# A change to a kernel

A Trainium2 kernel in raw Bass. Each change is traced through the code before it is run; then its result is given, and at the end why.

## The inputs

From the reference program:

~~~python
kernel_name = 'mk_audio_tower_d1_tok_audfeat512_r4_ec619f'
~~~

The reference program's inputs, by name, type and shape:

~~~text
x: float32 [32, 125, 64]
L0_tok_kernel: float32 [9, 64, 128]
L0_tok_bias: float32 [128]
L0_attn_Wk: float32 [128, 128]
L0_attn_bk: float32 [128]
L0_attn_Wv: float32 [128, 128]
L0_attn_bv: float32 [128]
L0_attn_Wq: float32 [128, 128]
L0_attn_bq: float32 [128]
L0_attn_Wo: float32 [128, 128]
L0_attn_bo: float32 [128]
L0_ffn_gate_w: float32 [8, 128]
L0_ffn_base_w1: float32 [8, 256, 128]
L0_ffn_spline_w1: float32 [8, 256, 128, 8]
L0_ffn_scaler_w1: float32 [8, 256, 128]
L0_ffn_base_w2: float32 [8, 256, 128]
L0_ffn_spline_w2: float32 [8, 256, 128, 8]
L0_ffn_scaler_w2: float32 [8, 256, 128]
L0_ffn_base_w3: float32 [8, 128, 256]
L0_ffn_spline_w3: float32 [8, 128, 256, 8]
L0_ffn_scaler_w3: float32 [8, 128, 256]
~~~

## The kernel

This version passes the check below. Parts that the changes do not touch are left out, as marked.

~~~python
from contextlib import ExitStack
import numpy as np
import concourse.bass as bass
from concourse import mybir
from concourse.alu_op_type import AluOpType as ALU
ACT = mybir.ActivationFunctionType
AX = mybir.AxisListType
F32 = mybir.dt.float32
I32 = mybir.dt.int32
U32 = mybir.dt.uint32
B, L, C = 32, 125, 64
K, D = 9, 128
S = L - K + 1
TOK = B * S
NE, TOPK, FF = 8, 2, 256
NB = 8
KC = NB + 1
NBLK = 6
BLK = KC * D
RAW = BLK + D
GB = 4
NG = B // GB
GT = GB * S
TAPS2 = (K + 1) // 2
TS = 128
NT = (TOK * TOPK + NE * (TS - 1)) // TS
REG = TOK + TS
RW = D + 2
WPG = NE * NBLK // NG
EPS_LN = 1e-5
EPS_TOK = 1e-7
LAM_HALF = 1.0 / (1.0 + EPS_TOK)
H_GRID = 2.0 / 5
ROOT3 = 3.0 ** 0.5
# ... lines 35 to 41 stand in the diff
    _at += _n
NCONST = _at
def constants():
    c = np.zeros((D, NCONST), np.float32)
    def put(name, a):
        c[:a.shape[0], _cols[name][0]:_cols[name][1]] = a
    put("ident", np.eye(D))
    s, t = np.arange(S)[:, None], np.arange(S)[None, :]
    put("decay", np.where(t > s, 0.1 * 0.9 ** np.maximum(t - 1 - s, 0), 0.0))
# ... lines 51 to 57 stand in the diff
    put("half", np.full((D, GB), 0.5))
    put("minushalf", np.full((D, GB), -0.5))
    put("region", np.tile(np.arange(NE) * REG, (D, 1)))
    return c
def audio_tower(nc, x2, wconv, wattn, battn, wgate, wraw, consts, out):
    with ExitStack() as ctx:
        groups_memory = ExitStack()
        held_by = [ctx]
        def sb(name, shape, dt=F32):
            return held_by[0].enter_context(nc.sbuf_tensor(name, shape, dt))
        def ps(name, shape):
            return ctx.enter_context(nc.psum_tensor(name, shape, F32))
        def sem(name):
            return ctx.enter_context(nc.semaphore(name))
        w_scaled = nc.dram_tensor("w_scaled", (NE * NBLK, D, BLK), F32).ap()
        routed = nc.dram_tensor("routed", (NE * REG + TS, RW), F32).ap()
        cst = sb("cst", [D, NCONST])
        def const(name, rows=D):
            return cst[0:rows, _cols[name][0]:_cols[name][1]]
        wc = sb("wc", [D, TAPS2 * D])
# ... lines 78 to 86 stand in the diff
        nt_f = sb("nt_f", [D, NE])
        end_a = sb("end_a", [D, NE])
        end_b = sb("end_b", [D, NE])
        first = sb("first", [D, NE])
# ... lines 91 to 128 left out
        ve2 = [sb(f"ve2{p}", [S, GB]) for p in range(2)]
        rstd2 = [sb(f"rstd2{p}", [S, GB]) for p in range(2)]
        rows = [sb(f"rows{p}", [S, GB, TOPK, RW]) for p in range(2)]
        x2T = [sb(f"x2T{p}", [D, GT]) for p in range(2)]
# ... lines 133 to 151 stand in the diff
        xr = [sb(f"xr{p}", [TS, D]) for p in range(2)]
        tag = [sb(f"tag{p}", [TS, 2]) for p in range(2)]
        u_in = [sb(f"u_in{p}", [D, TS]) for p in range(2)]
        th_in = sb("th_in", [D, TS])
        feat_in = [sb(f"feat_in{p}", [D, KC, TS]) for p in range(2)]
        dist_in = sb("dist_in", [D, NB, TS])
        z_in = sb("z_in", [D, NB, TS])
        a2_in = sb("a2_in", [D, NB, TS])
        z2_in = sb("z2_in", [D, NB, TS])
        u_mid = sb("u_mid", [D, 2, TS])
        th_mid = sb("th_mid", [D, 2, TS])
        feat_mid = [sb(f"feat_mid{p}", [D, KC, 2, TS]) for p in range(2)]
        dist_mid = sb("dist_mid", [D, NB, 2, TS])
        m_mid = sb("m_mid", [D, NB, 2, TS])
        a2_mid = sb("a2_mid", [D, NB, 2, TS])
        z2_mid = sb("z2_mid", [D, NB, 2, TS])
        g2 = sb("g2", [D, 2, TS])
        ye = [sb(f"ye{p}", [TS, D]) for p in range(2)]
# ... lines 170 to 183 left out
        place_ps = bank[6][:, 64:64 + (GB + 1) * NE].rearrange("p (b n) -> p b n", b=GB + 1)
        hid_ps = [[bank[2 * p + i][:, 0:2 * TS].rearrange("p (k n) -> p k n", k=2) for i in range(2)]
                  for p in range(2)]
        y_ps = [bank[4 + p][:, 0:D] for p in range(2)]
        xT_ps = [bank[6 + p][:, 0:TS] for p in range(2)]
        n_ld = sem("params_loaded")
        s = {n: sem(n) for n in (
            "x_squared", "sq_pairs", "sq_quads", "window_sums", "wsq_ready", "wnorm_ready",
            "wnorm_eps", "winv_ready", "wscale_ready", "conv_done", "tanh_done", "y_biased", "h_ready",
            "hb_ready", "stats1", "aggr1", "var1", "rstd1_ready", "xn_ready", "xnT_done", "xnT_ready",
# ... lines 194 to 203 stand in the diff
            "u_mid_ready", "dist_mid_ready", "m_mid_ready", "th_mid_ready", "a2_mid_ready", "z2_mid_ready",
            "x_mid_ready", "y_mid_ready", "silu_mid_ready", "feat_mid_ready", "half_used", "ye_ready", "out_added", "pool_goes_on")}
        x_loaded = [sem(f"x_loaded{p}") for p in range(2)]
        h2_stored = [sem(f"h2_stored{p}") for p in range(2)]
# ... lines 208 to 215 stand in the diff
        def nth(n, p, each=1):
            return 8 * each * (n - p + 2)
        NPARAM = 5
        def held(eng):
            eng.wait_ge(n_ld, 16 * NPARAM)
        def sp_group(sp, g, p):
            if due(g - 1):
                sp.wait_ge(s["conv_done"], g - 1)
            if due(g - 1):
# ... lines 225 to 254 stand in the diff
                pe.wait_ge(s["wsq_ready"], g)
            for b in range(GB):
                pe.matmul(wsq_ps[:, b:b + 1], xq4[p][:, b * L:b * L + S], const("ones")[:, 0:1],
                          start=True, stop=False)
                mm = pe.matmul(wsq_ps[:, b:b + 1], xq[p][0:C, b * L + K - 1:b * L + K - 1 + S],
                               const("ones")[0:C, 0:1], start=False, stop=True)
            mm.then_inc(s["window_sums"], 1)
        def pe_conv(pe, g, p, b):
            if b == 0:
                pe.wait_ge(x_loaded[p], nth(g, p))
                if due(g - 1):
                    pe.wait_ge(s["tanh_done"], g - 1)
            for j in range(TAPS2):
                n = D if j < TAPS2 - 1 else C
                mm = pe.matmul(conv_ps[p][:, b, :], xs[p][0:n, b * L + 2 * j:b * L + 2 * j + S],
                               wc[0:n, j * D:(j + 1) * D], start=(j == 0), stop=(j == TAPS2 - 1))
            if b == GB - 1:
                mm.then_inc(s["conv_done"], 1)
        def pe_xnT(pe, g, p):
            pe.wait_ge(s["xn_ready"], g + 1)
            if due(g):
                pe.wait_ge(s["am_ready"], g)
            for b in range(GB):
                mm = pe.transpose(xnT_ps[:, b * S:(b + 1) * S], xn[p][:, b, :], const("ident", S)[:, 0:S])
            mm.then_inc(s["xnT_done"], 1)
# ... lines 280 to 310 left out
                mm = pe.matmul(o_ps[:, b, :], memT[p][:, b * S:(b + 1) * S], wa[:, 3 * D:4 * D],
                               start=True, stop=True)
            mm.then_inc(s["o_done"], 1)
# ... lines 314 to 322 stand in the diff
            mm.then_inc(s["x2T_done"], 1)
        def pe_logits(pe, g, p):
            pe.wait_ge(s["x2T_ready"], g + 1)
            for b in range(GB):
# ... lines 327 to 334 stand in the diff
            act.wait_ge(x_loaded[p], nth(g, p))
            if due(g - 1):
                act.wait_ge(s["window_sums"], g - 1)
# ... lines 338 to 365 left out
        def act_x2(act, g, p):
            act.wait_ge(s["x2_ready"], g + 1)
            if due(nth(g - 2, p, GB * TOPK)):
                act.wait_ge(rows_sent[p], nth(g - 2, p, GB * TOPK))
# ... lines 370 to 376 left out
        def act_e2(act, g, p):
            act.wait_ge(s["dlg_ready"], g + 1)
            if due(g - 1):
                act.wait_ge(s["gate2_ready"], g - 1)
            nc.scalar.activation(e2[p][:], dlg[p][:], ACT.Exp).then_inc(s["e2_ready"], 1)
        def pool_sq(pool, g, p):
# ... lines 383 to 386 left out
            pool.tensor_tensor(xq2[p][:, 0:w2], xq[p][:, 0:w2], xq[p][:, 2:w2 + 2], ALU.add
# ... lines 388 to 391 left out
            pool.tensor_tensor(xq4[p][:, 0:w4], xq2[p][:, 0:w4], xq2[p][:, 4:w4 + 4], ALU.add
                               ).then_inc(s["sq_quads"], 1)
        def pool_wnorm(pool, g, p):
# ... lines 395 to 397 left out
            pool.tensor_tensor(wnorm[p][:], wsq[p][:], const("half", S), ALU.pow).then_inc(s["wnorm_ready"], 1)
        def pool_bias(pool, g, p):
            pool.wait_ge(s["tanh_done"], g + 1)
            yb = const("b_tok", S).unsqueeze(1).broadcast_to([S, GB, D])
            pool.tensor_tensor(y[p][:], y[p][:], yb, ALU.add).then_inc(s["y_biased"], 1)
        def pool_rstd1(pool, g, p):
# ... lines 404 to 406 left out
            pool.tensor_tensor(rstd1[p][:], ve1[p][:], const("minushalf", S), ALU.pow
                               ).then_inc(s["rstd1_ready"], 1)
        def pool_hb(pool, g, p):
# ... lines 410 to 412 left out
            ob = const("b_o", S).unsqueeze(1).broadcast_to([S, GB, D])
            pool.tensor_tensor(hb[p][:], h[p][:], ob, ALU.add).then_inc(s["hb_ready"], 1)
        def pool_rstd2(pool, g, p):
            pool.wait_ge(s["var2"], g + 1)
            if due(g - 1):
                pool.wait_ge(s["x2_ready"], g - 1)
# ... lines 419 to 431 stand in the diff
                    pool.indirect_dma_start(routed, bass.IndirectOffsetOnAxis(pos[p][:, i:i + 1], 0),
                                            rows[p][:, b, k, :], None).then_inc(rows_sent[p], 16)
        def dve_wsq(dve, g, p):
            dve.wait_ge(s["window_sums"], g + 1)
            if due(g - 1):
                dve.wait_ge(s["wnorm_ready"], g - 1)
            nc.vector.tensor_scalar(wsq[p][:], wsq_ps, 0.0, None, ALU.max).then_inc(s["wsq_ready"], 1)
        def dve_wscale(dve, g, p):
            dve.wait_ge(s["wnorm_ready"], g + 1)
            nc.vector.tensor_scalar(wnorm_e[p][:], wnorm[p][:], EPS_TOK, None, ALU.add
                                    ).then_inc(s["wnorm_eps"], 1)
            dve.wait_ge(s["wnorm_eps"], g + 1)
            nc.vector.reciprocal(winv[p][:], wnorm_e[p][:]).then_inc(s["winv_ready"], 1)
            dve.wait_ge(s["winv_ready"], g + 1)
            if due(g - 1):
                dve.wait_ge(s["tanh_done"], g - 1)
            nc.vector.tensor_scalar(wscale[p][:], winv[p][:], 1.0, LAM_HALF, ALU.min, ALU.mult
                                    ).then_inc(s["wscale_ready"], 1)
        def dve_ln(dve, g, p, src, st, mv, ve, stats, aggr, var):
# ... lines 451 to 453 left out
            held(dve)
# ... lines 455 to 459 left out
            nc.vector.tensor_scalar(ve[p][:], mv[p][:, :, 1], EPS_LN, None, ALU.add).then_inc(s[var], 1)
        def dve_h(dve, g, p):
            dve.wait_ge(s["y_biased"], g + 1)
            if due(g - 1):
                dve.wait_ge(s["hb_ready"], g - 1)
            nc.vector.tensor_scalar(h[p][:], y[p][:], 0.0, None, ALU.max).then_inc(s["h_ready"], 1)
            dve.wait_ge(s["h_ready"], g + 1)
            if due(g - 1):
                dve.wait_ge(s["rstd1_ready"], g - 1)
            dve_ln(dve, g, p, h, st1, mv1, ve1, "stats1", "aggr1", "var1")
        def dve_xn(dve, g, p):
# ... lines 471 to 473 left out
            for b in range(GB):
                i = nc.vector.tensor_scalar(xn[p][:, b, :], h[p][:, b, :], mv1[p][:, b, 0:1],
                                            rstd1[p][:, b:b + 1], ALU.subtract, ALU.mult)
            i.then_inc(s["xn_ready"], 1)
        def dve_v(dve, g, p):
            dve.wait_ge(s["qkv_done"], g + 1)
            if due(g - 1):
                dve.wait_ge(s["mem_done"], g - 1)
            nc.vector.tensor_tensor(v[p][:], v_ps, const("b_v", S).unsqueeze(1).broadcast_to([S, GB, D]),
                                    ALU.add).then_inc(s["v_ready"], 1)
        def dve_am(dve, g, p):
# ... lines 485 to 487 left out
            nc.vector.tensor_tensor(am[p][:], at_ps, const("decay", S).unsqueeze(1).broadcast_to([S, GB, S]),
                                    ALU.mult).then_inc(s["am_ready"], 1)
        def dve_h2(dve, g, p):
            dve.wait_ge(s["o_done"], g + 1)
            dve.wait_ge(s["hb_ready"], g + 1)
            if due(nth(g - 2, p)):
                dve.wait_ge(h2_stored[p], nth(g - 2, p))
            nc.vector.tensor_tensor(h2[p][:], o_ps, hb[p][:], ALU.add).then_inc(s["h2_ready"], 1)
# ... lines 496 to 499 left out
        def dve_x2(dve, g, p):
            dve.wait_ge(s["rstd2_ready"], g + 1)
            if due(nth(g - 2, p, GB * TOPK)):
                dve.wait_ge(rows_sent[p], nth(g - 2, p, GB * TOPK))
            if due(g - 1):
                dve.wait_ge(s["x2T_done"], g - 1)
            for b in range(GB):
                i = nc.vector.tensor_scalar(rows[p][:, b, 0, 0:D], h2[p][:, b, :], mv2[p][:, b, 0:1],
                                            rstd2[p][:, b:b + 1], ALU.subtract, ALU.mult)
            i.then_inc(s["x2_ready"], 1)
            ids = rows[p][:].bitcast(I32)[:, :, :, D + 1]
            tok = cst[0:S, bass.ds(_cols["token"][0] + g * GB, GB)]
# ... lines 512 to 556 stand in the diff
            dve.wait_ge(s["e21_ready"], g + 1)
            nc.vector.reciprocal(rows[p][:, :, 0, D], e21[p][:]).then_inc(s["gate1_ready"], 1)
# ... lines 559 to 588 stand in the diff
            engine_step(1, 1, 0, None)
            engine_step(0, 2, 1, 0)
            engine_step(1, 3, 2, 1)
# ... lines 592 to 598 left out
        def _(sp):
            sp.dma_start(cst[:], consts).then_inc(n_ld, 16)
            sp.dma_start(wc[:], wconv).then_inc(n_ld, 16)
            sp.dma_start(wa[:], wattn).then_inc(n_ld, 16)
            sp.dma_start(ba[:], battn).then_inc(n_ld, 16)
            sp.dma_start(wg[:], wgate).then_inc(n_ld, 16)
            def step(par, g1, g2_, g3):
# ... lines 606 to 624 stand in the diff
                r = sp.value_load(tile_row[0:1, bass.ds(t, 1)], min_val=0, max_val=NE * REG)
                sp.dma_start(xr[p][:], routed[bass.ds(r, TS), 0:D]).then_inc(row_loaded[p], 16)
            def load_block(k, blk, new):
                src = w_scaled[bass.ds(blk + k, 1)].rearrange("o p c -> (o p) c")
                dst = wb[k][:].rearrange("p c o -> p (c o)")
                if new is None:
                    sp.dma_start(dst, src).then_inc(blk_loaded[k], 16)
                else:
                    sp.dma_start(dst, src, cond=(new > 0)).then_inc(blk_loaded[k], 16)
# ... lines 634 to 644 stand in the diff
                    sp.wait_ge(s["hidden_done"], 4 * (t - 1) + k + 1)
                    load_block(k, blk, new)
            def last_blocks(t):
                blk, new = tile_info(t)
                for k in range(4, NBLK):
                    sp.wait_ge(s["half_used"], 2 * (t - 1) + k - 3)
                    load_block(k, blk, new)
            load_rows(2, 0)
            for t in range(1, 4):
                load_rows(t + 2, t % 2)
                first_blocks(t)
            with sp.Fori(2, NT // 2 - 1) as j:
                for p in range(2):
                    load_rows(j * 2 + p + 2, p)
# ... lines 659 to 666 left out
            for k in range(NBLK):
                sp.wait_ge(blk_loaded[k], 16 * NT)
            for p in range(2):
                sp.wait_ge(h2_stored[p], nth(NG - 2 + p, p))
        @block.tensor
        def _(pe):
# ... lines 673 to 684 stand in the diff
                    pe_conv(pe, g1, par, 2)
                if g3 is not None:
                    pe_x2T(pe, g3, par)
                if g2_ is not None:
                    pe_scores(pe, g2_, 1 - par)
                if g3 is not None:
                    pe_logits(pe, g3, par)
                if g1 is not None:
                    pe_conv(pe, g1, par, 3)
                if g2_ is not None:
                    pe_mem(pe, g2_, 1 - par)
                    pe_o(pe, g2_, 1 - par)
                if g3 is not None:
                    pe_places(pe, g3, par)
            steps(step, pe)
            def turn_x(t, p):
                pe.wait_ge(row_loaded[p], nth(t, p))
                if due(t - 1):
                    pe.wait_ge(s["u_in_ready"], t - 1)
                pe.transpose(xT_ps[p], xr[p][:], const("ident")).then_inc(s["xT_done"], 1)
# ... lines 705 to 744 left out
        def _(act):
            act.wait_ge(n_ld, 16 * NPARAM)
            def step(par, g1, g2_, g3):
                if g1 is not None:
                    act_square(act, g1, par)
                if g2_ is not None:
                    act_xnT(act, g2_, 1 - par)
                if g3 is not None:
                    act_x2T(act, g3, par)
                if g2_ is not None:
                    act_qk(act, g2_, 1 - par)
                if g3 is not None:
                    act_x2(act, g3, par)
                    act_e2(act, g3, par)
                if g1 is not None:
                    act_tanh(act, g1, par)
                if g2_ is not None:
                    act_memT(act, g2_, 1 - par)
# ... lines 763 to 768 left out
            def distances(u, dist):
                for i in range(NB):
# ... lines 771 to 813 left out
            def gated(t, p):
                act.wait_ge(s["half_used"], 2 * t + 2)
                act.wait_ge(tag_loaded[p], nth(t, p))
# ... lines 817 to 820 left out
            def tile_step(t, p):
# ... lines 822 to 827 left out
                if not isinstance(t, int) or t + 2 < NT:
# ... lines 829 to 852 left out
        def _(pool):
            pool.wait_ge(n_ld, 16 * NPARAM)
            def step(par, g1, g2_, g3):
                if g1 is not None:
                    pool_sq(pool, g1, par)
# ... lines 858 to 871 stand in the diff
            pool.dma_start(routed[NE * REG:NE * REG + TS], padrow[:]).then_inc(s["pad_sent"], 16)
            pool.dma_start(out[TOK:TOK + TS], padrow[:, 0:D]).then_inc(s["dump_zeroed"], 16)
            pool.wait_ge(s["dump_zeroed"], 16)
            for p in range(2):
                pool.wait_ge(h2_stored[p], nth(NG - 2 + p, p))
            def add(t, p):
# ... lines 878 to 880 left out
                pool.sem_inc(s["pool_goes_on"], 1)
                pool.indirect_dma_start(out, bass.IndirectOffsetOnAxis(tag[p][:, 1:2].bitcast(I32), 0),
                                        ye[p][:], None, compute_op=ALU.add).then_inc(s["out_added"], 16)
            def load_tags(t, p):
                r = pool.value_load(tile_row[0:1, bass.ds(t, 1)], min_val=0, max_val=NE * REG)
                if due(t - 1):
                    pool.wait_ge(s["out_added"], 16 * (t - 1))
                pool.sem_inc(s["pool_goes_on"], 1)
                pool.dma_start(tag[p][:], routed[bass.ds(r, TS), D:RW]).then_inc(tag_loaded[p], 16)
            for i in range(2):
                pool.wait_ge(rows_sent[i], nth(NG - 2 + i, i, GB * TOPK))
            pool.wait_ge(s["pad_sent"], 16 * (NE + 1))
            pool.wait_ge(s["tables_ready"], 1)
            load_tags(0, 0)
            load_tags(1, 1)
            add(0, 0)
            load_tags(2, 0)
            add(1, 1)
            load_tags(3, 1)
            with pool.Fori(1, NT // 2 - 1) as j:
                for p in range(2):
                    add(j * 2 + p, p)
                    load_tags(j * 2 + p + 2, p)
            add(NT - 2, 0)
            add(NT - 1, 1)
            pool.wait_ge(s["out_added"], 16 * NT)
# ... lines 907 to 956 stand in the diff
            a, b = end_a, end_b
            for d in (1, 2, 4):
                link(nc.vector.tensor_copy(b[:, 0:d], a[:, 0:d]))
                link(nc.vector.tensor_tensor(b[:, d:NE], a[:, d:NE], a[:, 0:NE - d], ALU.add))
                a, b = b, a
            end = a
            link(nc.vector.tensor_tensor(first[:], end[:], nt_f[:], ALU.subtract))
            link(nc.vector.scalar_tensor_tensor(base[:, 0:NE], first[:], -float(TS), const("region"),
                                                ALU.mult, ALU.add))
            tiles = const("tile", 1)
            n1 = NT + 1
            link(nc.vector.tensor_tensor(past[:], tiles.unsqueeze(2).broadcast_to([1, n1, NE]),
                                         end[0:1].unsqueeze(1).broadcast_to([1, n1, NE]), ALU.is_ge))
            link(nc.vector.tensor_reduce(past_n[:], past[:], AX.X, ALU.add))
            link(nc.vector.tensor_tensor(is_e[:], expert9[:].unsqueeze(1).broadcast_to([1, n1, NE + 1]),
                                         past_n[:].unsqueeze(2).broadcast_to([1, n1, NE + 1]), ALU.is_equal))
            link(nc.vector.tensor_tensor(rs_e[:], is_e[:], base[0:1].unsqueeze(1).broadcast_to([1, n1, NE + 1]),
                                         ALU.mult))
            link(nc.vector.scalar_tensor_tensor(rs_e[:, :, NE], tiles, -float(TS), is_e[:, :, NE],
                                                ALU.mult, ALU.mult))
            link(nc.vector.scalar_tensor_tensor(rs_e[:, :, NE], is_e[:, :, NE], float(NE * REG),
                                                rs_e[:, :, NE], ALU.mult, ALU.add))
            link(nc.vector.tensor_reduce(rs_f[:], rs_e[:], AX.X, ALU.add))
            link(nc.vector.scalar_tensor_tensor(rs_f[:], tiles, float(TS), rs_f[:], ALU.mult, ALU.add))
            link(nc.vector.tensor_copy(tile_row[:], rs_f[:]))
            link(nc.vector.tensor_scalar(eidx[:], past_n[:], float(NE - 1), float(NBLK), ALU.min, ALU.mult))
            link(nc.vector.tensor_copy(tile_blk[:], eidx[:]))
            link(nc.vector.memset(tile_new[:, 0:1], 1))
            nc.vector.tensor_tensor(tile_new[:, 1:n1], eidx[:, 1:n1], eidx[:, 0:n1 - 1], ALU.not_equal
                                    ).then_inc(s["tables_ready"], 1)
            def silu(th, u, feat):
                return nc.vector.scalar_tensor_tensor(feat, th, 1.0, u, ALU.add, ALU.mult)
            def finish_in(t, p):
# ... lines 990 to 992 left out
                silu(th_in[:], u_in[p][:], feat_in[p][:, NB]).then_inc(s["silu_in_ready"], 1)
                dve.wait_ge(s["a2_in_ready"], t + 1)
                nc.vector.tensor_tensor(a2_in[:], a2_in[:], z_in[:], ALU.mult).then_inc(s["x_in_ready"], 1)
                dve.wait_ge(s["z2_in_ready"], t + 1)
                nc.vector.tensor_tensor(z2_in[:], z2_in[:], z_in[:], ALU.mult).then_inc(s["y_in_ready"], 1)
                dve.wait_ge(s["x_in_ready"], t + 1)
                dve.wait_ge(s["y_in_ready"], t + 1)
                nc.vector.scalar_tensor_tensor(feat_in[p][:, 0:NB], a2_in[:], 4.0, z2_in[:], ALU.subtract,
                                               ALU.min, reverse0=True).then_inc(s["feat_in_ready"], 1)
            def product(t, p):
# ... lines 1003 to 1005 left out
                nc.vector.tensor_tensor(u_mid[:], hid_ps[p][0], g2[:], ALU.mult).then_inc(s["u_mid_ready"], 1)
            def cut_mid(t, p):
                dve.wait_ge(s["dist_mid_ready"], t + 1)
                nc.vector.tensor_scalar(m_mid[:], dist_mid[:], 2.0, 2.0, ALU.min, ALU.subtract
# ... lines 1010 to 1013 left out
                silu(th_mid[:], u_mid[:], feat_mid[p][:, NB]).then_inc(s["silu_mid_ready"], 1)
            def finish_mid(t, p):
                dve.wait_ge(s["a2_mid_ready"], t + 1)
                nc.vector.tensor_tensor(a2_mid[:], a2_mid[:], m_mid[:], ALU.mult).then_inc(s["x_mid_ready"], 1)
                dve.wait_ge(s["z2_mid_ready"], t + 1)
                nc.vector.tensor_tensor(z2_mid[:], z2_mid[:], m_mid[:], ALU.mult).then_inc(s["y_mid_ready"], 1)
                dve.wait_ge(s["x_mid_ready"], t + 1)
                dve.wait_ge(s["y_mid_ready"], t + 1)
                nc.vector.scalar_tensor_tensor(feat_mid[p][:, 0:NB], a2_mid[:], -4.0, z2_mid[:], ALU.subtract,
                                               ALU.max, reverse0=True).then_inc(s["feat_mid_ready"], 1)
            def tile_step(t, p):
                if not isinstance(t, int) or t + 1 < NT:
# ... lines 1026 to 1044 left out
def kernel(x, L0_tok_kernel, L0_tok_bias, L0_attn_Wk, L0_attn_bk, L0_attn_Wv, L0_attn_bv, L0_attn_Wq, L0_attn_bq,
# ... lines 1046 to 1050 left out
    xt = np.asarray(x).transpose(2, 0, 1).reshape(C, B * L)
    x2 = np.zeros((2 * C, B * L), xt.dtype)
    x2[:C] = xt
    x2[C:, :-1] = xt[:, 1:]
    taps = np.zeros((2 * TAPS2, C, D), xt.dtype)
    taps[:K] = np.asarray(L0_tok_kernel)
    wconv = taps.reshape(TAPS2, 2 * C, D).transpose(1, 0, 2).reshape(2 * C, TAPS2 * D)
    wattn = np.concatenate([np.asarray(w) for w in (L0_attn_Wk, L0_attn_Wv, L0_attn_Wq, L0_attn_Wo)], axis=1)
# ... lines 1059 to 1069 left out
    wraw = np.concatenate([
# ... lines 1071 to 1079 left out
        args.append(nc.dram_tensor(name, a.shape, mybir.dt.from_np(arrays[name].dtype), kind="ExternalInput").ap())
# ... lines 1081 to 1084 left out
~~~

## The check

Each version is built for the chip and then run in the instruction-level simulator with its race detector on. The run must end, and the outputs must be finite and agree with the reference within bounds. A version can fail by a data race, a semaphore race, a deadlock, NaN or inf, wrong values, a read of memory that it has not written, or a refusal by the build. The simulator fills memory that was never written with NaN and refuses most reads of bytes that still belong to an earlier tile.

## Change 1, to the kernel above

~~~diff
--- before.py
+++ after.py
@@ -35,7 +35,7 @@
 assert NT % 2 == 0 and NG % 2 == 0 and WPG == NBLK
 _cols = {}
 _at = 0
-for _name, _n in (("ident", D), ("decay", S), ("before", S), ("ones", D), ("expert", NE), ("padrow", NE),
+for _name, _n in (("ident", D), ("decay", S), ("before", S), ("ones", D), ("expert", NE), ("lane", 1),
                   ("dump", 1), ("token", B), ("tile", NT + 1), ("half", GB), ("minushalf", GB),
                   ("b_tok", D), ("b_v", D), ("b_o", D), ("region", NE)):
     _cols[_name] = (_at, _at + _n)
@@ -51,7 +51,7 @@
     put("before", (s < t).astype(np.float32))
     put("ones", np.ones((D, D)))
     put("expert", np.tile(np.arange(NE), (D, 1)))
-    put("padrow", np.arange(NE)[None, :] * REG + np.arange(D)[:, None])
+    put("lane", np.arange(D)[:, None])
     put("dump", TOK + np.arange(D)[:, None])
     put("token", np.arange(B)[None, :] * S + np.arange(D)[:, None])
     put("tile", np.tile(np.arange(NT + 1), (D, 1)))
@@ -78,9 +78,8 @@
         wa = sb("wa", [D, 4 * D])
         ba = sb("ba", [D, 2])
         wg = sb("wg", [D, NE])
-        count = [sb(f"count{p}", [D, NE]) for p in range(2)]
+        count = sb("count", [D, NE])
         padrow = sb("padrow", [D, RW])
-        padf = sb("padf", [D, NE])
         padi = sb("padi", [D, NE], I32)
         cnt_i = sb("cnt_i", [D, NE], I32)
         nt_i = sb("nt_i", [D, NE], I32)
@@ -133,19 +132,16 @@
         lg = [sb(f"lg{p}", [S, GB, NE]) for p in range(2)]
         top = [sb(f"top{p}", [S, GB, 8]) for p in range(2)]
         topi = [sb(f"topi{p}", [S, GB, 8], U32) for p in range(2)]
-        topf = [sb(f"topf{p}", [S, GB, TOPK]) for p in range(2)]
         dlg = [sb(f"dlg{p}", [S, GB]) for p in range(2)]
         e2 = [sb(f"e2{p}", [S, GB]) for p in range(2)]
         e21 = [sb(f"e21{p}", [S, GB]) for p in range(2)]
-        oh = [[sb(f"oh{k}{p}", [S, GB, NE]) for p in range(2)] for k in range(TOPK)]
+        hot = [sb(f"hot{p}", [S, GB, TOPK, NE]) for p in range(2)]
         chosen = [sb(f"chosen{p}", [S, GB, NE]) for p in range(2)]
-        cum = [sb(f"cum{p}", [S, GB + 1, NE]) for p in range(2)]
         place = [sb(f"place{p}", [S, GB, NE]) for p in range(2)]
-        placek = [[sb(f"placek{k}{p}", [S, GB, NE]) for p in range(2)] for k in range(TOPK)]
-        posf = [sb(f"posf{p}", [S, GB, TOPK]) for p in range(2)]
+        placek = [sb(f"placek{p}", [S, GB, TOPK, NE]) for p in range(2)]
         pos = [sb(f"pos{p}", [S, GB * TOPK], I32) for p in range(2)]
         start_at = [sb(f"start_at{p}", [D, NE]) for p in range(2)]
-        wst = [sb(f"wst{i}", [D, RAW]) for i in range(3)]
+        wst = [sb(f"wst{i}", [D, RAW]) for i in range(NBLK)]
         groups_memory.close()
         held_by[0] = ctx
         wb = [sb(f"wb{k}", [D, KC, D]) for k in range(NBLK)]
@@ -194,10 +190,10 @@
             "qkv_done", "qT_ready", "kT_ready", "v_ready", "scores_done", "am_ready", "mem_done",
             "memT_ready", "o_done", "h2_ready", "stats2", "aggr2", "var2", "rstd2_ready",
             "x2_ready", "x2_copied", "ids_ready", "x2T_done", "x2T_ready", "logits_done", "lg_ready",
-            "top_ready", "topi_ready", "topf_ready", "dlg_ready", "e2_ready", "e21_ready", "gate1_ready",
-            "gate2_ready", "oh1_ready", "oh2_ready", "chosen_ready", "cum_ready", "places_done",
-            "place_ready", "placek_ready", "posf_ready", "pos_ready", "count_ready", "start_ready",
-            "w_scaled_up", "setup", "table", "tables_ready",
+            "top_ready", "topi_ready", "dlg_ready", "e2_ready", "e21_ready", "gate1_ready",
+            "gate2_ready", "hot_ready", "chosen_ready", "places_done",
+            "place_ready", "placek_ready", "pos_ready", "start_ready",
+            "w_scaled_up", "setup", "table", "pad_rows", "tables_ready",
             "pad_sent", "dump_zeroed",
             "xT_done", "hidden_done", "g2_ready", "u_in_ready", "dist_in_ready", "z_in_ready", "th_in_ready",
             "a2_in_ready", "z2_in_ready", "x_in_ready", "y_in_ready", "silu_in_ready", "feat_in_ready",
@@ -208,8 +204,8 @@
         rows_sent = [sem(f"rows_sent{p}") for p in range(2)]
         row_loaded = [sem(f"row_loaded{p}") for p in range(2)]
         tag_loaded = [sem(f"tag_loaded{p}") for p in range(2)]
-        w_loaded = [sem(f"w_loaded{i}") for i in range(3)]
-        w_stored = [sem(f"w_stored{i}") for i in range(3)]
+        w_loaded = [sem(f"w_loaded{i}") for i in range(NBLK)]
+        w_stored = [sem(f"w_stored{i}") for i in range(NBLK)]
         blk_loaded = [sem(f"blk_loaded{k}") for k in range(NBLK)]
         def due(n):
             return not isinstance(n, int) or n > 0
@@ -225,30 +221,29 @@
                 sp.wait_ge(s["x_squared"], g - 1)
             sp.dma_start(xs[p][:], x2[:, bass.ds(g * GB * L, GB * L)]).then_inc(x_loaded[p], 16)
         def sp_weights(sp, g):
-            for i in range(WPG):
-                n = g * WPG + i
+            for i in range(NBLK):
+                n = g * NBLK + i
                 sp.wait_ge(s["w_scaled_up"], n + 1)
                 sp.dma_start(w_scaled[bass.ds(n, 1)].rearrange("o p c -> (o p) c"),
-                             wst[i % 3][:, 0:BLK]).then_inc(w_stored[i % 3], 16)
-                if isinstance(g, int) and not 3 <= n + 2 < NE * NBLK:
+                             wst[i][:, 0:BLK]).then_inc(w_stored[i], 16)
+                if isinstance(g, int) and n + 4 >= NE * NBLK:
                     continue
-                q = (i - 1) % 3
-                if due(16 * (g * (WPG // 3) + (i + 2) // 3)):
-                    sp.wait_ge(w_stored[q], 16 * (g * (WPG // 3) + (i + 2) // 3))
-                sp.dma_start(wst[q][:], wraw[bass.ds(n + 2, 1)].rearrange("o p c -> (o p) c")
+                q = (i + 4) % NBLK
+                left = g + 1 if i >= 2 else g
+                if due(left):
+                    sp.wait_ge(w_stored[q], 16 * left)
+                sp.dma_start(wst[q][:], wraw[bass.ds(n + 4, 1)].rearrange("o p c -> (o p) c")
                              ).then_inc(w_loaded[q], 16)
         def sp_h2(sp, g, p):
             sp.wait_ge(s["h2_ready"], g + 1)
             sp.dma_start(out[bass.ds(g * GT, GT)].rearrange("(b t) d -> t b d", b=GB), h2[p][:]
                          ).then_inc(h2_stored[p], 16)
-        def dve_weights(dve, g):
-            for i in range(WPG):
-                n = g * WPG + i
-                dve.wait_ge(w_loaded[i % 3], 16 * (g * (WPG // 3) + i // 3 + 1))
-                w3 = wst[i % 3][:, 0:NB * D].rearrange("p (c o) -> p c o", c=NB)
-                scaler = wst[i % 3][:, BLK:RAW].unsqueeze(1).broadcast_to([D, NB, D])
-                nc.vector.scalar_tensor_tensor(w3, w3, 1.0 / 6.0 if i < 4 else -1.0 / 6.0, scaler, ALU.mult, ALU.mult
-                                               ).then_inc(s["w_scaled_up"], 1)
+        def dve_weight(dve, g, i):
+            dve.wait_ge(w_loaded[i], 16 * (g + 1))
+            w3 = wst[i][:, 0:NB * D].rearrange("p (c o) -> p c o", c=NB)
+            scaler = wst[i][:, BLK:RAW].unsqueeze(1).broadcast_to([D, NB, D])
+            nc.vector.scalar_tensor_tensor(w3, w3, 1.0 / 6.0 if i < 4 else -1.0 / 6.0, scaler,
+                                           ALU.mult, ALU.mult).then_inc(s["w_scaled_up"], 1)
         def pe_window(pe, g, p):
             pe.wait_ge(s["sq_quads"], g + 1)
             if due(g):
@@ -314,9 +309,7 @@
         def pe_x2T(pe, g, p):
             pe.wait_ge(s["x2_ready"], g + 1)
             if due(g):
-                pe.wait_ge(s["place_ready"], g)
-            if due(g):
-                pe.wait_ge(s["count_ready"], g)
+                pe.wait_ge(s["start_ready"], g)
             for b in range(GB):
                 mm = pe.transpose(x2T_ps[:, b * S:(b + 1) * S], rows[p][:, b, 0, 0:D],
                                   const("ident", S)[:, 0:S])
@@ -327,8 +320,11 @@
                 mm = pe.matmul(lg_ps[:, b, :], x2T[p][:, b * S:(b + 1) * S], wg[:], start=True, stop=True)
             mm.then_inc(s["logits_done"], 1)
         def pe_places(pe, g, p):
-            pe.wait_ge(s["cum_ready"], g + 1)
-            pe.matmul(place_ps[:], const("ones", S), cum[p][:], start=True, stop=True)
+            pe.wait_ge(s["chosen_ready"], g + 1)
+            for b in range(GB):
+                later = chosen[p][:, b, :].unsqueeze(1).broadcast_to([S, GB - b, NE])
+                pe.matmul(place_ps[:, b + 1:, :], const("ones", S), later, start=(b == 0), stop=True,
+                          skip_group_check=True)
             pe.matmul(place_ps[0:S, 0:GB, :], const("before", S), chosen[p][:], start=False, stop=True,
                       skip_group_check=True).then_inc(s["places_done"], 1)
         def act_square(act, g, p):
@@ -419,13 +415,13 @@
             pool.tensor_tensor(rstd2[p][:], ve2[p][:], const("minushalf", S), ALU.pow
                                ).then_inc(s["rstd2_ready"], 1)
         def pool_rows(pool, g, p):
-            held(pool)
             pool.wait_ge(s["pos_ready"], g + 1)
             pool.wait_ge(s["gate1_ready"], g + 1)
             pool.wait_ge(s["gate2_ready"], g + 1)
             pool.wait_ge(s["x2_ready"], g + 1)
             pool.wait_ge(s["x2_copied"], g + 1)
             pool.wait_ge(s["ids_ready"], g + 1)
+            pool.sem_inc(s["pool_goes_on"], 1)
             for b in range(GB):
                 for k in range(TOPK):
                     i = b * TOPK + k
@@ -512,45 +508,41 @@
             for k in range(TOPK):
                 i = nc.vector.tensor_copy(ids[:, :, k], tok)
             i.then_inc(s["ids_ready"], 1)
-        def dve_top(dve, g, p):
+        def dve_logits(dve, g, p):
             dve.wait_ge(s["logits_done"], g + 1)
             if due(g - 1):
                 dve.wait_ge(s["topi_ready"], g - 1)
             nc.vector.tensor_copy(lg[p][:], lg_ps).then_inc(s["lg_ready"], 1)
+        def dve_max(dve, g, p):
             held(dve)
             dve.wait_ge(s["lg_ready"], g + 1)
             for b in range(GB):
                 i = nc.vector.max(top[p][:, b, :], lg[p][:, b, :])
             i.then_inc(s["top_ready"], 1)
+        def dve_index(dve, g, p):
             dve.wait_ge(s["top_ready"], g + 1)
             nc.vector.tensor_tensor(dlg[p][:], top[p][:, :, 1], top[p][:, :, 0], ALU.subtract
                                     ).then_inc(s["dlg_ready"], 1)
+            if due(g - 1):
+                held(dve)
+                dve.wait_ge(s["hot_ready"], g - 1)
             for b in range(GB):
                 i = nc.vector.max_index(topi[p][:, b, :], top[p][:, b, :], lg[p][:, b, :])
             i.then_inc(s["topi_ready"], 1)
+        def dve_hot(dve, g, p):
             dve.wait_ge(s["topi_ready"], g + 1)
-            nc.vector.tensor_copy(topf[p][:], topi[p][:, :, 0:TOPK]).then_inc(s["topf_ready"], 1)
-            dve.wait_ge(s["topf_ready"], g + 1)
-            for k in range(TOPK):
-                ex = const("expert", S).unsqueeze(1).broadcast_to([S, GB, NE])
-                nc.vector.tensor_tensor(oh[k][p][:], ex, topf[p][:, :, k:k + 1].broadcast_to([S, GB, NE]),
-                                        ALU.is_equal).then_inc(s[f"oh{k + 1}_ready"], 1)
-            dve.wait_ge(s["oh1_ready"], g + 1)
-            dve.wait_ge(s["oh2_ready"], g + 1)
+            if due(g - 1):
+                dve.wait_ge(s["placek_ready"], g - 1)
+            shape = [S, GB, TOPK, NE]
+            nc.vector.tensor_tensor(hot[p][:], const("expert", S).unsqueeze(1).unsqueeze(1).broadcast_to(shape),
+                                    topi[p][:, :, 0:TOPK].unsqueeze(3).broadcast_to(shape), ALU.is_equal
+                                    ).then_inc(s["hot_ready"], 1)
+        def dve_chosen(dve, g, p):
+            dve.wait_ge(s["hot_ready"], g + 1)
             if due(g - 1):
                 dve.wait_ge(s["places_done"], g - 1)
-            nc.vector.tensor_tensor(chosen[p][:], oh[0][p][:], oh[1][p][:], ALU.add
+            nc.vector.tensor_tensor(chosen[p][:], hot[p][:, :, 0, :], hot[p][:, :, 1, :], ALU.add
                                     ).then_inc(s["chosen_ready"], 1)
-            dve.wait_ge(s["chosen_ready"], g + 1)
-            for b in range(1, GB + 1):
-                if b == 1:
-                    i = nc.vector.tensor_copy(cum[p][:, 1, :], chosen[p][:, 0, :])
-                else:
-                    i = nc.vector.tensor_tensor(cum[p][:, b, :], cum[p][:, b - 1, :], chosen[p][:, b - 1, :],
-                                                ALU.add)
-                i.then_inc(s["cum_ready"] if b == GB else s["table"], 1)
-                if b < GB:
-                    dve.wait_ge(s["table"], g * (GB - 1) + b)
         def dve_gates(dve, g, p):
             dve.wait_ge(s["e2_ready"], g + 1)
             nc.vector.tensor_scalar(e21[p][:], e2[p][:], 1.0, None, ALU.add).then_inc(s["e21_ready"], 1)
@@ -559,30 +551,23 @@
             dve.wait_ge(s["gate1_ready"], g + 1)
             nc.vector.tensor_tensor(rows[p][:, :, 1, D], e2[p][:], rows[p][:, :, 0, D], ALU.mult
                                     ).then_inc(s["gate2_ready"], 1)
-        def dve_places(dve, g, p):
-            q = 1 - p
+        def dve_place(dve, g, p):
             dve.wait_ge(s["places_done"], g + 1)
             nc.vector.tensor_tensor(place[p][:], place_ps[0:S, 0:GB, :],
                                     start_at[p][0:S].unsqueeze(1).broadcast_to([S, GB, NE]), ALU.add
                                     ).then_inc(s["place_ready"], 1)
-            nc.vector.tensor_tensor(count[q][:], place_ps[:, GB, :], count[p][:], ALU.add
-                                    ).then_inc(s["count_ready"], 1)
+            nc.vector.tensor_tensor(start_at[1 - p][:], place_ps[:, GB, :], start_at[p][:], ALU.add
+                                    ).then_inc(s["start_ready"], 1)
+        def dve_rows(dve, g, p):
             dve.wait_ge(s["place_ready"], g + 1)
-            for k in range(TOPK):
-                i = nc.vector.tensor_tensor(placek[k][p][:], place[p][:], oh[k][p][:], ALU.mult)
-            i.then_inc(s["placek_ready"], 1)
-            dve.wait_ge(s["count_ready"], g + 1)
-            nc.vector.tensor_tensor(start_at[q][:], count[q][:], const("region"), ALU.add
-                                    ).then_inc(s["start_ready"], 1)
+            nc.vector.tensor_tensor(placek[p][:], hot[p][:],
+                                    place[p][:].unsqueeze(2).broadcast_to([S, GB, TOPK, NE]), ALU.mult
+                                    ).then_inc(s["placek_ready"], 1)
             dve.wait_ge(s["placek_ready"], g + 1)
-            for k in range(TOPK):
-                i = nc.vector.tensor_reduce(posf[p][:, :, k], placek[k][p][:], AX.X, ALU.add)
-            i.then_inc(s["posf_ready"], 1)
-            dve.wait_ge(s["posf_ready"], g + 1)
-            if due(nth(g - 2, p, GB * TOPK)):
+            if due(g - 1):
                 dve.wait_ge(rows_sent[p], nth(g - 2, p, GB * TOPK))
-            nc.vector.tensor_copy(pos[p][:].rearrange("p (b k) -> p b k", b=GB), posf[p][:]
-                                  ).then_inc(s["pos_ready"], 1)
+            nc.vector.tensor_reduce(pos[p][:], placek[p][:].rearrange("p b k e -> p (b k) e"), AX.X, ALU.max
+                                    ).then_inc(s["pos_ready"], 1)
         def steps(engine_step, eng):
             n = NG
             engine_step(0, 0, None, None)
@@ -606,19 +591,16 @@
                 if g1 is not None:
                     sp_group(sp, g1, par)
                     if isinstance(g1, int) and g1 == 0:
-                        for i in range(3):
+                        for i in range(4):
                             sp.dma_start(wst[i][:], wraw[i]).then_inc(w_loaded[i], 16)
                 if g2_ is not None:
                     sp_weights(sp, g2_)
                 if g3 is not None:
                     sp_h2(sp, g3, par)
             steps(step, sp)
-            for i in range(3):
-                sp.wait_ge(w_stored[i], 16 * NE * NBLK // 3)
+            for i in range(NBLK):
+                sp.wait_ge(w_stored[i], 16 * NE)
             sp.wait_ge(s["tables_ready"], 1)
-            for p in range(2):
-                sp.wait_ge(rows_sent[p], nth(NG - 2 + p, p, GB * TOPK))
-            sp.wait_ge(s["pad_sent"], 16 * (NE + 1))
             def load_rows(t, p):
                 if due(t - 1):
                     sp.wait_ge(s["xT_done"], t - 1)
@@ -634,11 +616,14 @@
             def tile_info(t):
                 return (sp.value_load(tile_blk[0:1, bass.ds(t, 1)], min_val=0, max_val=(NE - 1) * NBLK),
                         sp.value_load(tile_new[0:1, bass.ds(t, 1)], min_val=0, max_val=1))
-            load_rows(0, 0)
-            load_rows(1, 1)
             blk0 = sp.value_load(tile_blk[0:1, 0:1], min_val=0, max_val=(NE - 1) * NBLK)
             for k in range(NBLK):
                 load_block(k, blk0, None)
+            for p in range(2):
+                sp.wait_ge(rows_sent[p], nth(NG - 2 + p, p, GB * TOPK))
+            sp.wait_ge(s["pad_sent"], 16 * (NE + 1))
+            load_rows(0, 0)
+            load_rows(1, 1)
             def first_blocks(t):
                 blk, new = tile_info(t)
                 for k in range(4):
@@ -673,12 +658,12 @@
             pe.wait_ge(n_ld, 16 * NPARAM)
             def step(par, g1, g2_, g3):
                 if g1 is not None:
-                    pe_window(pe, g1, par)
                     pe_conv(pe, g1, par, 0)
                 if g2_ is not None:
                     pe_xnT(pe, g2_, 1 - par)
                 if g1 is not None:
                     pe_conv(pe, g1, par, 1)
+                    pe_window(pe, g1, par)
                 if g2_ is not None:
                     pe_qkv(pe, g2_, 1 - par)
                 if g1 is not None:
@@ -858,14 +843,15 @@
                     pool_wnorm(pool, g1, par)
                 if g3 is not None:
                     pool_rstd2(pool, g3, par)
+                    if due(g3):
+                        pool_rows(pool, g3 - 1, 1 - par)
                 if g1 is not None:
                     pool_bias(pool, g1, par)
                     pool_hb(pool, g1, par)
                     pool_rstd1(pool, g1, par)
-                if g3 is not None:
-                    pool_rows(pool, g3, par)
             steps(step, pool)
-            pool.wait_ge(s["table"], NG * (GB - 1) + 2)
+            pool_rows(pool, NG - 1, (NG - 1) % 2)
+            pool.wait_ge(s["pad_rows"], 1)
             for e in range(NE):
                 pool.indirect_dma_start(routed, bass.IndirectOffsetOnAxis(padi[:, e:e + 1], 0),
                                         padrow[:], None).then_inc(s["pad_sent"], 16)
@@ -907,50 +893,65 @@
         @block.vector
         def _(dve):
             dve.wait_ge(n_ld, 16 * NPARAM)
-            for p in range(2):
-                nc.vector.memset(cum[p][:, 0, :], 0.0).then_inc(s["setup"], 1)
-            nc.vector.memset(count[0][:], 0.0).then_inc(s["setup"], 1)
             nc.vector.tensor_copy(start_at[0][:], const("region")).then_inc(s["setup"], 1)
             nc.vector.memset(padrow[:, 0:D + 1], 0.0).then_inc(s["setup"], 1)
             nc.vector.tensor_copy(padrow[:].bitcast(I32)[:, D + 1:D + 2], const("dump")).then_inc(s["setup"], 1)
             nc.vector.memset(expert9[:, NE:NE + 1], float(NE)).then_inc(s["setup"], 1)
             nc.vector.tensor_copy(expert9[:, 0:NE], const("expert", 1)).then_inc(s["setup"], 1)
             nc.vector.memset(base[:, NE:NE + 1], 0.0).then_inc(s["setup"], 1)
-            dve.wait_ge(s["setup"], 9)
+            dve.wait_ge(s["setup"], 6)
             def step(par, g1, g2_, g3):
-                if g1 is not None:
-                    dve_wsq(dve, g1, par)
+                def weight(i):
+                    if g2_ is not None:
+                        dve_weight(dve, g2_, i)
                 if g3 is not None:
                     dve_x2(dve, g3, par)
-                if g1 is not None:
-                    dve_wscale(dve, g1, par)
+                weight(0)
                 if g2_ is not None:
                     dve_v(dve, g2_, 1 - par)
-                if g3 is not None:
-                    dve_top(dve, g3, par)
+                if g1 is not None:
+                    dve_wsq(dve, g1, par)
+                weight(1)
+                if g1 is not None:
+                    dve_wscale(dve, g1, par)
+                if g3 is not None:
+                    dve_logits(dve, g3, par)
                 if g2_ is not None:
                     dve_am(dve, g2_, 1 - par)
                 if g3 is not None:
+                    dve_max(dve, g3, par)
+                weight(2)
+                if g3 is not None:
+                    dve_index(dve, g3, par)
+                weight(3)
+                if g3 is not None:
+                    dve_hot(dve, g3, par)
+                if g1 is not None:
+                    dve_h(dve, g1, par)
+                if g3 is not None:
+                    dve_chosen(dve, g3, par)
                     dve_gates(dve, g3, par)
-                if g1 is not None:
-                    dve_h(dve, g1, par)
-                if g3 is not None:
-                    dve_places(dve, g3, par)
+                weight(4)
                 if g2_ is not None:
-                    dve_weights(dve, g2_)
                     dve_h2(dve, g2_, 1 - par)
+                if g3 is not None:
+                    dve_place(dve, g3, par)
+                weight(5)
+                if g3 is not None:
+                    dve_rows(dve, g3, par)
                 if g1 is not None:
                     dve_xn(dve, g1, par)
             steps(step, dve)
-            done = [NG * (GB - 1)]
+            done = [0]
             def link(i):
                 i.then_inc(s["table"], 1)
                 done[0] += 1
                 dve.wait_ge(s["table"], done[0])
-            tot = count[0]
-            link(nc.vector.tensor_tensor(padf[:], const("padrow"), tot[:], ALU.add))
-            link(nc.vector.tensor_copy(padi[:], padf[:]))
-            link(nc.vector.tensor_scalar(cnt_i[:], tot[:], float(TS - 1), None, ALU.add))
+            dve.wait_ge(s["start_ready"], NG)
+            nc.vector.tensor_scalar(padi[:], start_at[0][:], const("lane"), None, ALU.add
+                                    ).then_inc(s["pad_rows"], 1)
+            link(nc.vector.tensor_tensor(count[:], start_at[0][:], const("region"), ALU.subtract))
+            link(nc.vector.tensor_scalar(cnt_i[:], count[:], float(TS - 1), None, ALU.add))
             link(nc.vector.tensor_scalar(nt_i[:], cnt_i[:], TS.bit_length() - 1, None, ALU.logical_shift_right))
             link(nc.vector.tensor_copy(nt_f[:], nt_i[:]))
             link(nc.vector.tensor_copy(end_a[:], nt_f[:]))
~~~

### Trace

1. The hunks in order.
 - Constants: `padrow` (NE columns) becomes `lane` (1 column).
 - Buffers: `count` single; `padf`, `topf`, `cum`, `posf` gone; `oh` becomes `hot`, `placek` merged; `wst` from 3 to 6 slots.
 - Semaphores: several removed, `hot_ready` and `pad_rows` added; `w_loaded`, `w_stored` six each.
 - `sp_weights` / `dve_weight`: load distance 2 to 4, one weight per call.
 - `pe_x2T`: waits `start_ready` only. `pe_places`: four broadcast matmuls in place of `cum`.
 - `pool_rows`: `held` replaced by `pool.sem_inc`.
 - Vector router functions split and rewritten; `pos` written straight by `tensor_reduce` max.
 - SP: block loads go ahead of the `rows_sent` and `pad_sent` waits.
 - PE step: `pe_window` moves behind `pe_conv` 1.
 - Pool step: `pool_rows` is one group late, after `pool_rstd2`.
 - Vector: setup of 6, a new step order, a shorter table chain.

2. Constants and tables. `padi` was `arange(NE)*REG + lane + count`. Now it is `start_at[0] + lane`, with `start_at` seeded from `region`. The last group g=7 has p=1 and writes `start_at[0]`, so slot 0 holds the end. `count = start_at[0] - region` restores the old total. Largest value: 8*(3744+128), about 31000, exact in fp32. `dve.wait_ge(s["start_ready"], NG)` covers the first read. Setup has six increments left and waits 6. This closes.

3. Weights. Slots 0 to 3 are preloaded. At i=0, q=4 and `left = g`; for g=0 no wait is due, and slot 4 is unused then. At i=2, q=0 and `left = g+1`: slot 0 was stored at i=0 of the same group, so 16*(g+1) is its count. Middle trip g=3, i=5: n=23, q=3, loads 27 after 64, that is four stores of slot 3. Last g=7: i=0 and 1 load 46 and 47; i≥2 has n+4≥48 and skips. Each slot loads eight times, matching `16 * (g + 1)` and the final `16 * NE`. This closes.

4. `pe_places`. `later` for b is written to blocks b+1 to 4, so block m receives the sum over b<m, the old `cum[m]`. Only b=0 sets start and it covers blocks 1 to 4. Block 0 is first written by the `before` matmul with start False. Its bits were cleared by b=0's start, since the Trainium skill's PSUM page says such a matmul clears the whole bank on the quadrants it writes; M=128 covers all four. Block 0 is therefore overwritten, not added to stale data. The other blocks accumulate. `chosen` is reused after `places_done` g-1. This closes.

5. Router. `hot` is one-hot for two ranks; `chosen` is their sum. `placek = hot * place`; max over experts equals the old sum, since places are non-negative and one entry is nonzero. `due(g - 1)` around `rows_sent[p]` skips g=0 and 1, where `nth` is 0, and for g=2 waits 64*2=128, the eight sends of group 0. This closes. The reduce reads SBUF and writes int32 `pos`, viewed [S,8] against a [S,8,NE] input; the shapes match.

6. `pe_x2T` drops `place_ready`. Does the remaining wait cover both reads of `place_ps`? The `place` add is issued before the `start_at` add on the same engine, which the Trainium skill calls strict FIFO. `start_ready` comes from the later one. Closed as to order.

7. Delayed `pool_rows`. In step g3 it sends group g3-1 with parity 1-par, and the tail sends NG-1=7. Every group is sent once. `dve_x2` for g needs `rows_sent` of g-2, which Pool sends in step g-1 of g3. That wait looks backward. It closes.

8. The SP block loads before `rows_sent`. `wb` overlays memory of the closed group stack. The offsets of the group buffers stand partly in left-out lines, so whether `wb` meets `rows` or `h2` is not settled here. `tables_ready` orders them after the Vector work.

9. The Vector step order. Old: `dve_wsq(g1)`, `dve_x2(g3)`, `dve_wscale(g1)`. New: `dve_x2(g3)`, `weight(0)`, `dve_v`, then `dve_wsq(g1)`. Can `dve_x2` wait on something that needs `dve_wsq` of the same step?
 - `dve_x2` begins with `dve.wait_ge(s["rstd2_ready"], g + 1)`.
 - `rstd2_ready` is incremented only by `pool_rstd2`.
 - The Pool step runs `pool_sq(pool, g1, par)`, `pool_wnorm(pool, g1, par)`, then `pool_rstd2(pool, g3, par)`. The diff leaves that order as it was.
 - `pool_wnorm` executes `pool.tensor_tensor(wnorm[p][:], wsq[p][:], const("half", S), ALU.pow)`. Its input `wsq[p]` is written by `dve_wsq`, which signals `wsq_ready`.

10. The trips by hand. Step (0,0,None,None): no g3, so Vector reaches `dve_wsq(0)`, `wsq_ready` becomes 1, and Pool passes `pool_wnorm(0)`. Step (1,1,0,None): Vector runs weight 0, `dve_v(0)`, then `dve_wsq(1)`, and `wsq_ready` becomes 2. Here `dve_v(0)` needs `qkv_done`, which comes from PE: `pe_conv` 0, `pe_xnT(0)`, `pe_conv` 1, `pe_window(1)`, `pe_qkv(0)`. `pe_window(1)` needs `sq_quads` 2 from Pool's `pool_sq(1)`, first in Pool's step, and `wsq_ready` 1, already there. No stall.

11. Step (0,2,1,0): Vector's first action is `dve_x2(0)`, waiting for `rstd2_ready` 1. Pool does `pool_sq(2)` and arrives at `pool_wnorm(2)`, which needs group 2's `wsq[0]`, so `wsq_ready` 3. That third increment is in `dve_wsq(2)`, later in Vector's queue than the blocked `dve_x2(0)`. `pool_rstd2(0)` is behind `pool_wnorm(2)` in Pool's queue. Vector waits for Pool and Pool waits for Vector.

12. Is there an escape? `pool_wnorm`'s wait stands in left-out lines 395 to 397. What is printed fixes the need: the operand is `wsq[p]` of group g, and the kernel passes with the race detector on, so an ordering with `dve_wsq(g)` must be there. No other printed signal says that `wsq[p]` is written: `wscale_ready` and `winv_ready` come after `wnorm_ready`. In the old order `dve_wsq(2)` stood ahead of `dve_x2(0)`, so the same Pool order had no cycle. An earlier `pool_rstd2(0)` does not exist, since g3=0 appears first in this step. The cycle holds on every schedule.

13. Remaining place: `dve_wsq` now reads its PSUM columns after `x2_ready`, which used to order that read ahead of `pe_x2T`. The bank of `wsq_ps` is left out, so a bank conflict there is open, and this point lies past the block.

14. Weighing. Steps 9 to 12 give a certain circular wait in the third step, met before the expert phase and before any of the open placement questions of steps 8 and 13. The arithmetic, slot counts and PSUM flags close. The forecast is a hang in step (0,2,1,0), with Vector held at `rstd2_ready` 1 and Pool held before group 2's `wnorm`.

Verdict before the run: it deadlocks (chance of passing: 4 in 100).

### Result

The version deadlocked.

~~~text
DeadlockException: Deadlock detected!
simulate(): machine quiescent with 26 timeline(s) still parked — deadlock:
  core 0 I-1663: parked on SemWait { wait: SyncWait { sync_type: semaphore, id: 136, ant_name: Some("x2_ready"), wait_mode: sem_ge_imm, wait_value: Some(1), wait_reg: None }, receive_overhead_ns: 29 }
  core 0 I-2645: parked on SemWait { wait: SyncWait { sync_type: semaphore, id: 139, ant_name: Some("x2T_done"), wait_mode: sem_ge_imm, wait_value: Some(1), wait_reg: None }, receive_overhead_ns: 8 }
  core 0 I-3232: parked on SemWait { wait: SyncWait { sync_type: semaphore, id: 105, ant_name: Some("wsq_ready"), wait_mode: sem_ge_imm, wait_value: Some(3), wait_reg: None }, receive_overhead_ns: 8 }
[cut]
~~~

## Trying a fix

Steps 11 and 12 found this. The `wsq_ready` 3 line fits Pool before `pool_wnorm(2)`; `x2_ready` 1 and `x2T_done` 1 fit PE and Scalar behind `dve_x2(0)`. Vector's own line is in the cut. `dve_wsq` must precede `dve_x2`, which also restores step 13's order.

~~~diff
--- before.py
+++ after.py
@@ -905,4 +905,6 @@
                     if g2_ is not None:
                         dve_weight(dve, g2_, i)
+                if g1 is not None:
+                    dve_wsq(dve, g1, par)
                 if g3 is not None:
                     dve_x2(dve, g3, par)
@@ -910,6 +912,4 @@
                 if g2_ is not None:
                     dve_v(dve, g2_, 1 - par)
-                if g1 is not None:
-                    dve_wsq(dve, g1, par)
                 weight(1)
                 if g1 is not None:
~~~

`dve_wsq(2)` needs `window_sums` 3. PE reaches `pe_window(2)` after two conv parts and `pe_xnT(1)`, whose `xn_ready` 2 is from the previous Vector step. Pool then passes `pool_wnorm(2)` and serves `dve_x2(0)`. Later Vector waits look back or reach work of PE, Pool, Scalar or SP that is ahead of them. The open risk is the early `wb` load over group buffers in left-out lines, and any race hidden behind the hang. Chance of passing: 77 in 100.

The patched version passed the check.

The run confirms that with `dve_wsq` first in the Vector step the simulator meets no deadlock or race; the patched version was not run on a chip. The patch cures the cycle and keeps the rest of the change. It gives up the new place of `dve_x2(dve, g3, par)` ahead of `dve_wsq(dve, g1, par)`. Placing `pool_rstd2` ahead of `pool_wnorm` in the Pool step is another place to mend.

## Why change 1 failed

Each engine works through its queue in order, so a wait may depend only on work that no queue holds behind that same wait. The rule comes from the code's in-order queues and from the message. Before the change, `dve_wsq(dve, g1, par)` stood first in the Vector step, so Pool got past `pool_wnorm`. A chip would hang too (not run): the debugging page of the Trainium skill names unsatisfiable semaphore waits as a cause of hangs.

The trace in hindsight. The forecast was right. Steps 9 to 12 decided it, and the message bears out the wait that step 12 inferred from left-out lines 395 to 397.

Step 7 holds: `dve_x2` of group g waits for the rows of group g-2, which Pool sends one step earlier. The run blocks at g3 = 0, before any such `rows_sent` wait is due.

Two wordings are loose, with no effect on the forecast. In step 1, `pe_x2T` still waits for `x2_ready`; `start_ready` replaces only its other two waits. In step 5, at most one entry is nonzero, since the first place of expert 0 is 0; the maximum still equals the old sum.

The doubts of steps 8 and 13 rested on left-out lines, and the failing run stopped before the expert phase. The patched version keeps the early `wb` loads and passes, so the checker does not object to them. It puts the `wsq_ps` read back ahead of `dve_x2`.

To carry over. When one engine's in-order step is rearranged across pipelined groups, list for each wait that moved, or whose producer moved, the producer and everything ahead of it on its own queue. Then trace the first and last steps and the first step in which all stages are active for a circular wait.
